# Start-up loads and weight preparation moved off ScalarE, and the probability-times-V matmuls regrouped, in a pre-norm attention and mixture-of-experts block

A Trainium2 kernel in raw Bass, reviewed for correctness before it was run.

## The reference

~~~python
import numpy as np
import jax
import jax.numpy as jnp
def _softmax(x, axis=-1):
    return jax.nn.softmax(x, axis=axis)
def _gelu(x):
    return jax.nn.gelu(x, approximate=True)
def _silu(x):
    return jax.nn.silu(x)
def _sigmoid(x):
    return jax.nn.sigmoid(x)
def _layernorm(x, axis=-1, eps=1e-05):
    m = jnp.mean(x, axis=axis, keepdims=True)
    v = jnp.var(x, axis=axis, keepdims=True)
    return (x - m) / jnp.sqrt(v + eps)
def _scatter_add(tgt, idx, src, axis=0):
    return tgt.at[idx].add(src)
def _segment_sum(src, seg, n):
    return jax.ops.segment_sum(src, seg, n)
kernel_name = 'mk_seq_preln_d1_jaxref_r8_0c5eb3'
def setup_inputs(seed: int=0):
    np.random.seed(seed)
    _w = jnp.asarray
    def _L0_attn_setup():
        import jax, jax.numpy as jnp
        import numpy as np
        WINDOW = 64
        def _block_local_attn(q, k, v, window):
            B, H, T, D = q.shape
            W = window
            nb = T // W
            scale = 1.0 / jnp.sqrt(jnp.asarray(D, q.dtype))
            qb = q.reshape(B, H, nb, W, D)
            kb = k.reshape(B, H, nb, W, D)
            vb = v.reshape(B, H, nb, W, D)
            kp = jnp.pad(kb, ((0, 0), (0, 0), (1, 0), (0, 0), (0, 0)))[:, :, :nb]
            vp = jnp.pad(vb, ((0, 0), (0, 0), (1, 0), (0, 0), (0, 0)))[:, :, :nb]
            k2 = jnp.concatenate([kp, kb], axis=3)
            v2 = jnp.concatenate([vp, vb], axis=3)
            i = jnp.arange(W)[:, None]
            j = jnp.arange(2 * W)[None, :]
            base = (j > i) & (j <= i + W)
            prev_ok = (jnp.arange(nb)[:, None] > 0) | (jnp.arange(2 * W)[None, :] >= W)
            mask = base[None, :, :] & prev_ok[:, None, :]
            scores = jnp.einsum('bhnqd,bhnkd->bhnqk', qb, k2) * scale
            scores = jnp.where(mask[None, None], scores, jnp.asarray(-1e+30, scores.dtype))
            p = jax.nn.softmax(scores, axis=-1)
            out = jnp.einsum('bhnqk,bhnkd->bhnqd', p, v2)
            return out.reshape(B, H, T, D)
        key = jax.random.key(seed)
        ks = jax.random.split(key, 5)
        B, T, C = (2, 1024, 128)
        s = 1.0 / np.sqrt(C)
        return {'x': jax.random.normal(ks[0], (B, T, C), dtype=jnp.float32), 'Wq': jax.random.normal(ks[1], (C, C), dtype=jnp.float32) * s, 'Wk': jax.random.normal(ks[2], (C, C), dtype=jnp.float32) * s, 'Wv': jax.random.normal(ks[3], (C, C), dtype=jnp.float32) * s, 'Wo': jax.random.normal(ks[4], (C, C), dtype=jnp.float32) * s}
    _L0_attn_in = _L0_attn_setup()
    def _L0_ffn_setup():
        import jax, jax.numpy as jnp
        import numpy as np
        H = 128
        M = 64
        E = 16
        TOP_K = 4
        N_GROUP = 4
        TOPK_GROUP = 2
        SCALE = 2.5
        B, S = (2, 128)
        def _gate(x2d, gate_kernel, gate_bias):
            n = x2d.shape[0]
            logits = jnp.dot(x2d.astype(jnp.float32), gate_kernel.astype(jnp.float32))
            scores = jax.nn.sigmoid(logits)
            scores_for_choice = scores + gate_bias
            group_scores = scores_for_choice.reshape(n, N_GROUP, E // N_GROUP)
            top2 = jax.lax.top_k(group_scores, k=2)[0]
            group_sum = jnp.sum(top2, axis=-1)
            group_idx = jax.lax.top_k(group_sum, k=TOPK_GROUP)[1]
            group_mask = jnp.zeros_like(group_sum).at[jnp.arange(n)[:, None], group_idx].set(1.0)
            score_mask = jnp.repeat(group_mask[:, :, None], E // N_GROUP, axis=2).reshape(n, E)
            masked_scores = jnp.where(score_mask > 0, scores_for_choice, 0.0)
            topk_weight, topk_idx = jax.lax.top_k(masked_scores, k=TOP_K)
            topk_weight = topk_weight / (jnp.sum(topk_weight, axis=-1, keepdims=True) + 1e-20)
            topk_weight = topk_weight * SCALE
            return (topk_idx, topk_weight)
        key = jax.random.key(seed)
        ks = jax.random.split(key, 9)
        sc_h = 1.0 / np.sqrt(H)
        sc_m = 1.0 / np.sqrt(M)
        return {'hidden_states': jax.random.normal(ks[0], (B, S, H), jnp.float32), 'gate_kernel': jax.random.normal(ks[1], (H, E), jnp.float32) * sc_h, 'gate_bias': jax.random.normal(ks[2], (E,), jnp.float32) * 0.01, 'w_gate': jax.random.normal(ks[3], (E, H, M), jnp.float32) * sc_h, 'w_up': jax.random.normal(ks[4], (E, H, M), jnp.float32) * sc_h, 'w_down': jax.random.normal(ks[5], (E, M, H), jnp.float32) * sc_m, 'sw_gate': jax.random.normal(ks[6], (H, 2 * M), jnp.float32) * sc_h, 'sw_up': jax.random.normal(ks[7], (H, 2 * M), jnp.float32) * sc_h, 'sw_down': jax.random.normal(ks[8], (2 * M, H), jnp.float32) * (1.0 / np.sqrt(2 * M))}
    _L0_ffn_in = _L0_ffn_setup()
    _d = {'L0_attn_x': _L0_attn_in['x'], 'L0_attn_Wq': _L0_attn_in['Wq'], 'L0_attn_Wk': _L0_attn_in['Wk'], 'L0_attn_Wv': _L0_attn_in['Wv'], 'L0_attn_Wo': _L0_attn_in['Wo'], 'L0_ffn_gate_kernel': _L0_ffn_in['gate_kernel'], 'L0_ffn_gate_bias': _L0_ffn_in['gate_bias'], 'L0_ffn_w_gate': _L0_ffn_in['w_gate'], 'L0_ffn_w_up': _L0_ffn_in['w_up'], 'L0_ffn_w_down': _L0_ffn_in['w_down'], 'L0_ffn_sw_gate': _L0_ffn_in['sw_gate'], 'L0_ffn_sw_up': _L0_ffn_in['sw_up'], 'L0_ffn_sw_down': _L0_ffn_in['sw_down']}
    _x0 = _d['L0_attn_x']
    _d['L0_attn_x'] = jax.random.normal(jax.random.fold_in(jax.random.key(seed), 1), (32, 256, 128), dtype=_x0.dtype)
    del _x0
    return _d
def reference(L0_attn_x, L0_attn_Wq, L0_attn_Wk, L0_attn_Wv, L0_attn_Wo, L0_ffn_gate_kernel, L0_ffn_gate_bias, L0_ffn_w_gate, L0_ffn_w_up, L0_ffn_w_down, L0_ffn_sw_gate, L0_ffn_sw_up, L0_ffn_sw_down):
    def _L0_attn_ref(x, Wq, Wk, Wv, Wo):
        import jax, jax.numpy as jnp
        import numpy as np
        WINDOW = 64
        def _block_local_attn(q, k, v, window):
            B, H, T, D = q.shape
            W = window
            nb = T // W
            scale = 1.0 / jnp.sqrt(jnp.asarray(D, q.dtype))
            qb = q.reshape(B, H, nb, W, D)
            kb = k.reshape(B, H, nb, W, D)
            vb = v.reshape(B, H, nb, W, D)
            kp = jnp.pad(kb, ((0, 0), (0, 0), (1, 0), (0, 0), (0, 0)))[:, :, :nb]
            vp = jnp.pad(vb, ((0, 0), (0, 0), (1, 0), (0, 0), (0, 0)))[:, :, :nb]
            k2 = jnp.concatenate([kp, kb], axis=3)
            v2 = jnp.concatenate([vp, vb], axis=3)
            i = jnp.arange(W)[:, None]
            j = jnp.arange(2 * W)[None, :]
            base = (j > i) & (j <= i + W)
            prev_ok = (jnp.arange(nb)[:, None] > 0) | (jnp.arange(2 * W)[None, :] >= W)
            mask = base[None, :, :] & prev_ok[:, None, :]
            scores = jnp.einsum('bhnqd,bhnkd->bhnqk', qb, k2) * scale
            scores = jnp.where(mask[None, None], scores, jnp.asarray(-1e+30, scores.dtype))
            p = jax.nn.softmax(scores, axis=-1)
            out = jnp.einsum('bhnqk,bhnkd->bhnqd', p, v2)
            return out.reshape(B, H, T, D)
        B, T, C = x.shape
        H = 16
        D = C // H
        q = (x @ Wq.T).reshape(B, T, H, D).transpose(0, 2, 1, 3)
        k = (x @ Wk.T).reshape(B, T, H, D).transpose(0, 2, 1, 3)
        v = (x @ Wv.T).reshape(B, T, H, D).transpose(0, 2, 1, 3)
        out = _block_local_attn(q, k, v, WINDOW)
        out = out.transpose(0, 2, 1, 3).reshape(B, T, C)
        return out @ Wo.T
    def _L0_ffn_ref(hidden_states, gate_kernel, gate_bias, w_gate, w_up, w_down, sw_gate, sw_up, sw_down):
        import jax, jax.numpy as jnp
        import numpy as np
        H = 128
        M = 64
        E = 16
        TOP_K = 4
        N_GROUP = 4
        TOPK_GROUP = 2
        SCALE = 2.5
        B, S = (2, 128)
        def _gate(x2d, gate_kernel, gate_bias):
            n = x2d.shape[0]
            logits = jnp.dot(x2d.astype(jnp.float32), gate_kernel.astype(jnp.float32))
            scores = jax.nn.sigmoid(logits)
            scores_for_choice = scores + gate_bias
            group_scores = scores_for_choice.reshape(n, N_GROUP, E // N_GROUP)
            top2 = jax.lax.top_k(group_scores, k=2)[0]
            group_sum = jnp.sum(top2, axis=-1)
            group_idx = jax.lax.top_k(group_sum, k=TOPK_GROUP)[1]
            group_mask = jnp.zeros_like(group_sum).at[jnp.arange(n)[:, None], group_idx].set(1.0)
            score_mask = jnp.repeat(group_mask[:, :, None], E // N_GROUP, axis=2).reshape(n, E)
            masked_scores = jnp.where(score_mask > 0, scores_for_choice, 0.0)
            topk_weight, topk_idx = jax.lax.top_k(masked_scores, k=TOP_K)
            topk_weight = topk_weight / (jnp.sum(topk_weight, axis=-1, keepdims=True) + 1e-20)
            topk_weight = topk_weight * SCALE
            return (topk_idx, topk_weight)
        orig_shape = hidden_states.shape
        x = hidden_states.reshape(-1, orig_shape[-1])
        topk_idx, topk_weight = _gate(x, gate_kernel, gate_bias)
        onehot = (topk_idx[:, :, None] == jnp.arange(E)[None, None, :]).astype(topk_weight.dtype)
        combine = jnp.einsum('nke,nk->ne', onehot, topk_weight)
        g = jnp.einsum('nh,ehm->enm', x, w_gate)
        u = jnp.einsum('nh,ehm->enm', x, w_up)
        inter = jax.nn.silu(g) * u
        y_e = jnp.einsum('enm,emh->enh', inter, w_down)
        y = jnp.einsum('ne,enh->nh', combine, y_e)
        shared = jnp.dot(jax.nn.silu(jnp.dot(x, sw_gate)) * jnp.dot(x, sw_up), sw_down)
        return (y + shared).reshape(orig_shape)
    x = L0_attn_x
    x = x + _L0_attn_ref(_layernorm(x, axis=-1), L0_attn_Wq, L0_attn_Wk, L0_attn_Wv, L0_attn_Wo)
    x = x + _L0_ffn_ref(_layernorm(x, axis=-1), L0_ffn_gate_kernel, L0_ffn_gate_bias, L0_ffn_w_gate, L0_ffn_w_up, L0_ffn_w_down, L0_ffn_sw_gate, L0_ffn_sw_up, L0_ffn_sw_down)
    return x
_drawn_inputs = setup_inputs
def setup_inputs(seed=0):
    import zlib
    import numpy as np
    out = dict(_drawn_inputs(seed))
    spreads = {}
    factors = {}
    for name, (base, spread) in spreads.items():
        noise = np.random.default_rng([zlib.crc32(name.encode()), seed]).standard_normal(out[name].shape)
        drawn = base * np.exp(spread * noise) if base else spread * noise
        out[name] = jnp.asarray(drawn.astype(out[name].dtype))
    for name, factor in factors.items():
        out[name] = (out[name] * factor).astype(out[name].dtype)
    return out
~~~

## The kernel before

This version passed the check below.

Parts that the change does not touch are left out, as marked.

~~~python
from collections import namedtuple
from contextlib import ExitStack
import concourse.bass as bass
from concourse import mybir
F32 = mybir.dt.float32
F32R = mybir.dt.float32r
BF16 = mybir.dt.bfloat16
ALU = mybir.AluOpType
ACT = mybir.ActivationFunctionType
AX_X = mybir.AxisListType.X
P = 128
B, T, C = 32, 256, 128
H, D, W = 16, 8, 64
E, M = 16, 64
TOP_K, N_GROUP, TOPK_GROUP, ROUTE_SCALE = 4, 4, 2, 2.5
EPS = 1e-5
Q_SCALE = float(D) ** -0.5
GB = 2
NG = B // GB
TOK = GB * T
NT = TOK // P
Q = 32
NQ = T // Q
NSB = GB * NQ
HG = H // 4
KW = W + Q
NU = NSB // 2
NP = E // 2
NF = NP + 1
assert NU == NP == 8
STEPS = 8
LN1 = 3
XT = 4
QP, KP, VP, VB = 5, 6, 6, 7
SC = 8
TR = 9
PV = 11
OE = 13
OT, ON, OW = 14, 15, 16
LN2 = 17
XT2 = 19
LG = 24
RT = 24
CT = 27
SH = 27
FF = 28
SP_BUFS = 4
DN = 29
YE = 37
RING = (3, 6)
EARLY, POST, WEIGHTS, LATE = range(4)
USES = sorted([(stage % STEPS, place, stage) for place, stages in (
    (EARLY, (VP, LG)), (LATE, (XT, QP, KP, XT2, XT2 + 4)),
    (POST, (OT, OT + 4, ON, ON + 4, OW, OW + 4)), (WEIGHTS, (CT,)))
    for stage in stages])
assert len({use[:2] for use in USES}) == len(USES)
SPLIT = ((LATE, XT), (LATE, XT2), (LATE, XT2 + 4))
LOOP_FIRST, LOOP_END = 6, NG
LAST_SLOT = NG - 1 + YE // STEPS
Slot = namedtuple("Slot", "n par fixed pair")
Use = namedtuple("Use", "bank before high")
Group = namedtuple("Group", "n par fixed")
def at(slot, s, stage, stride=1, count=1):
    for k in range(count):
        d = stage + k * stride
# ... lines 66 to 90 left out
def turn(g):
    return (g.n - g.par) * 8 + 16
def spread_turn(g, k):
    return 32 * (g.n * (NP // SP_BUFS) + k // SP_BUFS + 1)
CONSTS = {"ident": P, "headrow": 4, "grouprow": HG, "headcol": 32, "lower": N_GROUP * N_GROUP,
          "band": 2 * KW, "ident4": P, "spreadq": 4 * P}
CONST_AT, CONST_COLS = {}, 0
for _name, _cols in CONSTS.items():
    CONST_AT[_name] = CONST_COLS
    CONST_COLS += _cols
KEPT = CONST_AT["band"]
WQ, WK, WV, WO, GK = 0, C, 2 * C, 3 * C, 4 * C
WG = GK + E
WU = WG + NF * P
W_COLS = WU + NF * P
LOADS, FFN_LOADS = 5, 4
PREPARE = 7
ORDER_PER_SLOT = 5
ROUTING_DVE, ROUTING_POOL = 8, 5
NO_SCORE, GROUP_IN = -3.0e38, 2.0 ** 60
def preln_block_kernel(nc, x, w_att, gate_b, w_gu, w_down, sw_down, consts, out):
    with ExitStack() as ctx:
        def sb(name, shape, dt=F32):
            return ctx.enter_context(nc.sbuf_tensor(name, shape, dt))
        def sem(name):
            return ctx.enter_context(nc.semaphore(name))
        cst = sb("cst", [P, KEPT])
        w_hi = sb("w_hi", [P, W_COLS], F32R)
        w_lo = sb("w_lo", [P, W_COLS], F32R)
        wd = sb("wd", [P, NF, C])
        band = sb("band", [P, 2, KW], BF16)
        ident4 = sb("ident4", [P, P], BF16)
        bias_b = sb("bias_b", [P, E])
        holder = sb("holder", [P, 1])
        holder2 = sb("holder2", [P, 1])
        X = sb("X", [P, 2, NT, C])
# ... lines 127 to 154 left out
        OUT = sb("OUT", [P, 2, NT, C])
# ... lines 156 to 167 left out
        m8 = sb("m8", [P, NT, 9])
        m_out = sb("m_out", [P, NT, E + 4])
        kept = sb("kept", [P, NT, E])
        w_sum = sb("w_sum", [P, NT])
        comb = sb("comb", [P, NT, E])
        cT = sb("cT", [E, TOK])
        th = sb("th", [P, TOK])
        fa = sb("fa", [P, TOK])
        gate = sb("gate", [P, 2, TOK])
        tu = sb("tu", [P, 2, TOK])
        spread = sb("spread", [P, SP_BUFS, TOK])
        hh = sb("hh", [P, 2, TOK])
        hs = sb("hs", [P, TOK])
        gate2 = sb("gate2", [P, TOK])
        spare = probsT[:, :, :, :, :, :].rearrange("p b g t c q -> p (b g t c q)")
        stage = spare[:, 0:WG]
        cst_stage = spare[:, WG:WG + CONST_AT["spreadq"] - KEPT]
        ffn_stage = probsT[:, 1, :, :, :, :].rearrange("p g t c q -> p (g t c q)")[:, 0:W_COLS - WG]
        weights_t = nc.dram_tensor("weights_by_expert", (2, E, TOK), F32, kind="Internal").ap()
        PS = ctx.enter_context(nc.psum_tensor("PS", [P, 8, 512], F32))
        def const(name, rows=P):
            at_ = CONST_AT[name]
            if at_ >= KEPT:
                return cst_stage[0:rows, at_ - KEPT:at_ - KEPT + CONSTS[name]]
            return cst[0:rows, at_:at_ + CONSTS[name]]
        ident = const("ident")
        headrow = const("headrow")
        grouprow = const("grouprow")
        headcol = const("headcol")
        def by_lane(n):
            return stage[:, n:n + C].rearrange("p (g v d) -> p v g d", g=HG, v=4)
        def as_lanes(ap):
            return ap.rearrange("p (v g d) -> p v g d", v=4, g=HG)
        def tiles(ap):
            return ap.rearrange("p (n c) -> p n c", c=C)
# ... lines 203 to 258 left out
        x_t = x.rearrange("(g n p) c -> g p n c", n=NT, p=P)
        out_t = out.rearrange("(g n p) c -> g p n c", n=NT, p=P)
        def run_slots(eng, body):
            for n in range(LOOP_FIRST):
                body(Slot(n, n % 2, True, None))
            with eng.Fori(LOOP_FIRST // 2, LOOP_END // 2) as pair_of_slots:
                body(Slot(pair_of_slots * 2, 0, False, pair_of_slots))
                body(Slot(pair_of_slots * 2 + 1, 1, False, pair_of_slots))
            for n in range(LOOP_END, LAST_SLOT + 1):
                body(Slot(n, n % 2, True, None))
        block = ctx.enter_context(nc.Block())
        @block.sync
        def _(sp):
            sp.dma_start(X[:, 0, :, :], x_t[0]).then_inc(s_x[0], 16)
            sp.dma_start(cst[:, :], consts[:, 0:KEPT]).then_inc(s_w, 16)
            sp.dma_start(stage[:, 0:WG], w_att).then_inc(s_w, 16)
            sp.dma_start(wo[:, :], w_att[:, WO:WO + C]).then_inc(s_wf, 16)
            for rows in (slice(0, 64), slice(64, P)):
                sp.dma_start(cst_stage[rows, :], consts[0:64, KEPT:CONST_AT["spreadq"]]).then_inc(s_w, 16)
            sp.dma_start(bias_b[:, :], gate_b.partition_broadcast(P)).then_inc(s_w, 16)
            sp.dma_start(ffn_stage, w_gu).then_inc(s_wf, 16)
            sp.dma_start(wd[:, 0:NP, :], w_down.rearrange("(j p) c -> p j c", p=P)).then_inc(s_wf, 16)
            sp.dma_start(wd[:, NP, :], sw_down).then_inc(s_wf, 16)
            def load_x(sl, g):
                if not (g.fixed and g.n < 2):
                    taken(sp, slot_before(sl), XT % STEPS, LATE)
                sp.dma_start(X[:, g.par, :, :], x_t[g.n]).then_inc(s_x[g.par], 16)
            def spread_out(g, k):
                for e in range(2):
                    sp.dma_start(spread[M * e:M * e + M, k % SP_BUFS, :],
                                 weights_t[g.par, 2 * k + e].partition_broadcast(M)
                                 ).then_inc(s_spread[k % SP_BUFS], 16)
            def slot(sl):
                if not (sl.fixed and not 0 < sl.n < NG):
                    load_x(sl, Group(sl.n, sl.par, sl.fixed))
                for s in range(STEPS):
                    g, _ = at(sl, s, 25)
                    if g:
                        taken(sp, slot_before(sl), (OW + 4) % STEPS, POST)
                        if not (g.fixed and g.n < 2):
                            sp.wait_ge(s_st[g.par], turn(g) - 16)
                        sp.dma_start(OUT[:, g.par, :, :], H2[:, g.par, :, :]).then_inc(s_cp[g.par], 16)
                    g, _ = at(sl, s, 12)
                    if g:
                        if not (g.fixed and g.n < 2):
                            taken(sp, slot_before(sl), (OW + 4) % STEPS, POST)
                        sp.dma_start(X2[:, g.par, :, :], x_t[g.n]).then_inc(s_x2[g.par], 16)
                    g, _ = at(sl, s, CT)
                    if g:
                        taken(sp, sl, CT % STEPS, WEIGHTS)
                        sp.dma_start(weights_t[g.par], cT[:, :]).then_inc(s_wt, 16)
                        if not (g.fixed and g.n == 0):
                            sp.wait_ge(s_h, g.n * NP)
                        sp.wait_ge(s_wt, 16 * g.n + 16)
                        for k in range(SP_BUFS):
                            spread_out(g, k)
                    g, n = at(sl, s, FF + 1, 1, NP - SP_BUFS)
                    if g:
                        sp.wait_ge(s_h, g.n * NP + n + 1)
                        spread_out(g, n + SP_BUFS)
                    g, _ = at(sl, s, YE)
                    if g:
                        sp.wait_ge(s_y, g.n + 1)
                        sp.dma_start(out_t[g.n], OUT[:, g.par, :, :]).then_inc(s_st[g.par], 16)
            run_slots(sp, slot)
            for par in range(2):
                sp.wait_ge(s_st[par], 16 * NG // 2)
        @block.gpsimd
        def _(pool):
            tt = nc.gpsimd.tensor_tensor
            nc.gpsimd.memset(half_neg[:, :], -0.5).then_inc(s_pool, 1)
            nc.gpsimd.memset(eps[:, :], EPS).then_inc(s_pool, 1)
            nc.gpsimd.memset(gs[:, :, N_GROUP:N_GROUP + 8], NO_SCORE).then_inc(s_pool, 1)
            nc.gpsimd.memset(ms[:, :, E:E + 4], NO_SCORE).then_inc(s_pool, 1)
            nc.gpsimd.memset(m8[:, :, 0:1], 2e-20 * GROUP_IN).then_inc(s_pool, 1)
            pool.wait_ge(s_pool, 5)
            def slot(sl):
                for s in range(STEPS):
                    if sl.fixed and sl.n == 0 and s == PREPARE:
                        pool.wait_ge(s_cst, 3)
                        tt(w_lo[:, WG:W_COLS], ffn_stage, w_hi[:, WG:W_COLS].bitcast(F32),
                           ALU.subtract).then_inc(s_cst, 1)
                    if sl.fixed and sl.n == 0 and s == LN1 + 1:
                        pool.wait_ge(s_w, 16 * LOADS)
                        nc.gpsimd.tensor_scalar(bias2[:, :], bias_b[:, :], 2.0, 1.0, ALU.mult,
                                                ALU.add).then_inc(s_pool, 1)
                        nc.gpsimd.tensor_scalar(queryrow[:, :], headrow, Q_SCALE, 0.0, ALU.mult,
                                                ALU.add).then_inc(s_pool, 1)
                        tt(keyrow[:, :], grouprow[:, 0:2], grouprow[:, 2:4], ALU.add).then_inc(s_pool, 1)
                        pool.wait_ge(s_pool, 8)
                    g, _ = at(sl, s, LN1)
                    if g:
                        pool.wait_ge(s_mv1, g.n + 1)
                        wide = [P, NT, C]
                        tt(ve1[:, :], mv1[:, :, 1], eps[:, :], ALU.add).then_inc(s_rs1, 1)
                        tt(X[:, g.par, :, :], X[:, g.par, :, :], mv1[:, :, 0:1].broadcast_to(wide),
                           ALU.subtract).then_inc(s_xc, 1)
                        pool.wait_ge(s_rs1, 2 * g.n + 1)
                        tt(rs1[:, :], ve1[:, :], half_neg[:, :], ALU.pow).then_inc(s_rs1, 1)
                        pool.wait_ge(s_xc, g.n + 1)
                        pool.wait_ge(s_rs1, 2 * g.n + 2)
                        tt(X[:, g.par, :, :], X[:, g.par, :, :], rs1[:, :].unsqueeze(2).broadcast_to(wide),
                           ALU.mult).then_inc(s_xn1, 1)
                    g, k = at(sl, s, FF, 1, NP)
                    if g:
                        if not (g.fixed and g.n == 0 and k == 0):
                            pool.wait_ge(s_h, g.n * NP + k)
                        pool.wait_ge(s_gate, g.n * NP + k + 1)
                        pool.wait_ge(s_spread[k % SP_BUFS], spread_turn(g, k))
                        tt(gate2[:, :], gate[:, k % 2, :], spread[:, k % SP_BUFS, :], ALU.mult).then_inc(s_g2, 1)
                    g, part = at(sl, s, RT + 2)
                    if g:
                        pool.wait_ge(s_rt, g.n * ROUTING_DVE + 8)
                        tt(kept[:, :, :], ms[:, :, 0:E], m_out[:, :, 0:E], ALU.subtract).then_inc(s_rp, 1)
                        pool.wait_ge(s_rp, g.n * ROUTING_POOL + 5)
                        tt(comb[:, :, :], kept[:, :, :], w_sum[:, :].unsqueeze(2).broadcast_to([P, NT, E]),
                           ALU.mult).then_inc(s_cb, 1)
                    g, k = at(sl, s, FF, 1, NP)
                    if g:
                        pool.wait_ge(s_g2, g.n * NP + k + 1)
                        pool.wait_ge(s_tu, g.n * NF + k + 2)
                        tt(hh[:, k % 2, :], gate2[:, :], tu[:, k % 2, :], ALU.mult).then_inc(s_h, 1)
                    g, part = at(sl, s, RT, 1, 2)
                    if g:
# ... lines 383 to 385 left out
                    if g and part == 0:
                        taken(pool, sl, s, EARLY)
                        tt(sc3, th_r[:, :].rearrange("p (n e) -> p n e", n=NT),
                           bias2[:, :].unsqueeze(1).broadcast_to(full), ALU.add).then_inc(s_rp, 1)
                        pool.wait_ge(s_rp, n0 + 1)
                        tt(pair[:, :, 0:3], s4[:, :, 0:3], s4[:, :, 1:4], ALU.add)
                        tt(pair[:, :, 3:5], s4[:, :, 0:2], s4[:, :, 2:4], ALU.add)
                        tt(pair[:, :, 5:6], s4[:, :, 0:1], s4[:, :, 3:4], ALU.add).then_inc(s_rp, 1)
                    if g and part == 1:
                        pool.wait_ge(s_rt, g.n * ROUTING_DVE + 4)
                        tt(g_in[:, :, :], gs[:, :, 0:N_GROUP], g_out[:, :, 0:N_GROUP], ALU.subtract).then_inc(s_rp, 1)
                        pool.wait_ge(s_rp, n0 + 3)
                        tt(ms[:, :, 0:E].rearrange("p n (g e) -> p n g e", e=4),
                           sc3.rearrange("p n (g e) -> p n g e", e=4),
                           g_in[:, :, :].unsqueeze(3).broadcast_to([P, NT, N_GROUP, 4]), ALU.mult).then_inc(s_rp, 1)
                    g, b = at(sl, s, LN2, 4, GB)
                    if g:
                        turns = g.n * GB + b
                        pool.wait_ge(s_mv2, turns + 1)
                        wide = [P, 2, C]
                        tt(ve2[:, :], mv2[:, :, 1], eps[:, 0:2], ALU.add).then_inc(s_rs2, 1)
                        if b == 1:
                            taken(pool, sl, XT2 % STEPS, LATE)
                        elif not (g.fixed and g.n == 0):
                            taken(pool, slot_before(sl), (XT2 + 4) % STEPS, LATE)
                        tt(xn2[:, :, :], H2[:, g.par, 2 * b:2 * b + 2, :], mv2[:, :, 0:1].broadcast_to(wide),
                           ALU.subtract).then_inc(s_xc2, 1)
                        pool.wait_ge(s_rs2, 2 * turns + 1)
                        tt(rs2[:, :], ve2[:, :], half_neg[:, 0:2], ALU.pow).then_inc(s_rs2, 1)
                        pool.wait_ge(s_xc2, turns + 1)
                        pool.wait_ge(s_rs2, 2 * turns + 2)
                        tt(xn2[:, :, :], xn2[:, :, :], rs2[:, :].unsqueeze(2).broadcast_to(wide),
                           ALU.mult).then_inc(s_xn2, 1)
            run_slots(pool, slot)
        @block.scalar
        def _(act):
            def copy(dst, src, **kw):
                return nc.scalar.activation(dst, src, ACT.Copy, **kw)
            act.wait_ge(s_w, 16 * LOADS)
            copy(w_hi[:, WQ:WV], stage[:, WQ:WV])
            copy(as_lanes(w_hi[:, WV:WV + C]), by_lane(WV))
            copy(w_hi[:, WO:WG], stage[:, WO:WG]).then_inc(s_cst, 1)
            def slot(sl):
                for s in range(STEPS):
                    if sl.fixed and sl.n == 0 and s in (1, 2):
                        nc.scalar.activation(v_bd[:, s - 1, :, :, 1, :].rearrange("p n g f -> p (n g) f"),
                                             headcol.unsqueeze(1).broadcast_to([P, NSB * HG, 32]),
                                             ACT.Copy).then_inc(s_ones, 1)
                    if sl.fixed and sl.n == 0 and s == PREPARE:
                        act.wait_ge(s_wf, 16 * FFN_LOADS)
                        act.wait_ge(s_cst, 2)
                        copy(w_hi[:, WG:W_COLS], ffn_stage).then_inc(s_cst, 1)
                    g, _ = at(sl, s, LG)
                    if g:
                        side, bank = filled(act, sl, s, EARLY)
                        nc.scalar.activation(th_r[:, :], bank[:, 0:NT * E], ACT.Tanh,
                                             scale=0.5).then_inc(s_taken[side], 1)
                    g, k = at(sl, s, FF, 1, NP)
                    if g:
                        act.wait_ge(s_g, g.n * NF + k + 2)
                        nc.scalar.activation(th[:, :], PS[:, 4, :], ACT.Tanh, scale=0.5).then_inc(s_th, 1)
                        copy(gate[:, k % 2, :], PS[:, 4, :]).then_inc(s_gate, 1)
                    g, b = at(sl, s, ON, 4, GB)
                    if g:
                        side, bank = filled(act, sl, s, POST)
                        copy(oT[:, :], bank[:, 0:T]).then_inc(s_taken[side], 1)
                    g, _ = at(sl, s, CT)
                    if g:
                        side, bank = filled(act, sl, s, WEIGHTS)
                        if not (g.fixed and g.n == 0):
                            act.wait_ge(s_wt, 16 * g.n)
                        copy(cT[:, :], bank[0:E, :], scale=0.5 * ROUTE_SCALE).then_inc(s_taken[side], 1)
                    g, _ = at(sl, s, SH)
                    if g:
                        act.wait_ge(s_g, g.n * NF + 1)
                        if not (g.fixed and g.n == 0):
                            act.wait_ge(s_fa, g.n)
                        nc.scalar.activation(th[:, :], PS[:, 4, :], ACT.Tanh, scale=0.5).then_inc(s_th, 1)
                    g, _ = at(sl, s, XT)
                    if g:
                        side, bank = filled(act, sl, s, LATE)
                        copy(xT_hi[:, :], bank).then_inc(s_high[side], 1)
                    g, b = at(sl, s, XT2, 4, GB)
                    if g:
                        side, bank = filled(act, sl, s, LATE)
                        copy(x2_hi[:, g.par, T * b:T * b + T], bank[:, 0:T]).then_inc(s_high[side], 1)
                    g, u = at(sl, s, SC, 1, NU)
                    if g:
                        j0 = Q if u % 4 == 0 else 0
                        if u >= 2 or not (g.fixed and g.n == 0):
                            act.wait_ge(s_pt, g.n * NU + u - 1)
                        for rows in range(2):
                            act.wait_ge(s_m, 2 * (g.n * NU + u) + rows + 1)
                            for n in range(4):
                                tt, e = divmod(n, 2)
                                ins = nc.scalar.activation(
                                    probs[:, u % 2, tt, 2 * rows + e, j0:KW], PS[:, rows, n * KW + j0:n * KW + KW],
                                    ACT.Exp, bias=neg_max[:, rows, n:n + 1])
                            ins.then_inc(s_p, 1)
                    g, _ = at(sl, s, QP)
                    if g:
                        if g.fixed and g.n == 0:
                            act.wait_ge(s_pool, 8)
                        side, bank = filled(act, sl, s, LATE)
                        for v in range(4):
                            ins = copy(q_by_head[:, g.par, :, v, :], blocks(bank), scale=queryrow[:, v:v + 1])
                        ins.then_inc(s_taken[side], 1)
                    g, _ = at(sl, s, KP)
                    if g:
                        side, bank = filled(act, sl, s, LATE)
                        for e in range(2):
                            ins = copy(k_by_row[:, g.par, e, :], bank, scale=keyrow[:, e:e + 1])
                        ins.then_inc(s_taken[side], 1)
                    g, b = at(sl, s, OE, 4, GB)
                    if g:
                        act.wait_ge(s_o_ps, g.n * GB + b + 1)
                        copy(o_f[:, :, :], PS[:, 2, :].rearrange("p (j q) -> p j q", j=2)).then_inc(s_o, 1)
                    g, half = at(sl, s, VB, 1, 2)
                    if g:
                        if half == 0:
                            taken(act, slot_before(sl) if s == 0 else sl, VP % STEPS, EARLY)
                        for v in (2 * half, 2 * half + 1):
                            ins = copy(v_bd[:, g.par, :, :, 0, D * v:D * v + D].rearrange("p n g d -> p (n g) d"),
# ... lines 509 to 513 left out
        def _(dve):
# ... lines 515 to 573 left out
                        ins = v_.match_replace(m_out[:, n, :], m8[:, n, 1:9], ms[:, n, :], 0.0)
                    ins.then_inc(s_rt, 1)
                    v_.reciprocal(w_sum[:, :], w_sum[:, :]).then_inc(s_rt, 1)
            def slot(sl):
                order["done"] = 0 if sl.fixed or sl.par == 0 else order["done"]
                if not sl.fixed and sl.par == 1:
                    order["done"] = 0
                for s in range(STEPS):
                    if sl.fixed and sl.n == 0 and s == LN1 + 1:
                        dve.wait_ge(s_w, 16 * LOADS)
                        v_.tensor_copy(band[:, :, :], const("band").rearrange("p (a k) -> p a k", a=2))
                        v_.tensor_copy(ident4[:, :], const("ident4"))
                        dve.wait_ge(s_cst, 1)
                        v_.tensor_tensor(w_lo[:, WQ:WV], stage[:, WQ:WV], w_hi[:, WQ:WV].bitcast(F32), ALU.subtract)
                        v_.tensor_tensor(as_lanes(w_lo[:, WV:WV + C]), by_lane(WV),
                                         as_lanes(w_hi[:, WV:WV + C].bitcast(F32)), ALU.subtract)
                        v_.tensor_tensor(w_lo[:, WO:WG], stage[:, WO:WG], w_hi[:, WO:WG].bitcast(F32),
                                         ALU.subtract).then_inc(s_cst, 1)
                    if sl.fixed and sl.n == 0 and s == PREPARE:
                        dve.wait_ge(s_cst, 4)
                    g, u = at(sl, s, TR, 1, NU)
                    if g:
                        b, t0 = u // 4, 2 * (u % 4)
                        dve.wait_ge(s_p, 2 * (g.n * NU + u + 1))
                        c0 = 1 if u % 4 == 0 else 0
                        for tt in range(2):
                            ins = v_.transpose(
                                probsT[:, b, :, t0 + tt, c0:3, :].rearrange("p g c q -> p g (c q)"),
                                probs[:, u % 2, tt, :, c0 * Q:KW])
                        ins.then_inc(s_pt, 1)
                    g, _ = at(sl, s, VP)
                    if g:
                        side, bank = filled(dve, sl, s, EARLY)
                        if not (g.fixed and g.n == 0):
                            dve.wait_ge(s_vb, g.n)
                        v_.transpose(v_keys[:, :, :, :].rearrange("p n g d -> p (n g d)"), bank
                                     ).then_inc(s_taken[side], 1)
                    g, _ = at(sl, s, YE)
                    if g:
                        dve.wait_ge(s_dn, g.n + 1)
                        dve.wait_ge(s_cp[g.par], turn(g))
                        v_.tensor_tensor(OUT[:, g.par, :, :], tiles(PS[:, 7, :]), OUT[:, g.par, :, :],
                                         ALU.add).then_inc(s_y, 1)
                    g, _ = at(sl, s, LN1)
                    if g:
# ... lines 619 to 621 left out
                    if g:
                        dve.wait_ge(s_th, g.n * NF + k + 2)
                        dve.wait_ge(s_u, g.n * NF + k + 2)
                        v_.scalar_tensor_tensor(tu[:, k % 2, :], th[:, :], 1.0, PS[:, 5, :], ALU.add,
                                                ALU.mult).then_inc(s_tu, 1)
                    routing(sl, s, 2)
                    routing(sl, s, 3)
                    g, u = at(sl, s, SC, 1, NU)
                    for rows in range(2):
                        if g:
                            j0 = Q if u % 4 == 0 else 0
                            dve.wait_ge(s_s, 2 * (g.n * NU + u) + rows + 1)
                            src = PS[:, rows, 0:4 * KW].rearrange("p (n k) -> p n k", n=4)
                            v_.tensor_reduce(neg_max[:, rows, :], src[:, :, j0:KW],
# ... lines 636 to 642 left out
                    if g:
# ... lines 644 to 646 left out
                        v_.tensor_tensor(o_n[:, :, :].rearrange("p n (a v d) -> p (n a) v d", v=4, d=D),
                                         o_t[:, :, 0, :, :],
                                         o_rs[:, :, :].unsqueeze(3).broadcast_to([P, 8, 4, D]),
                                         ALU.mult).then_inc(s_taken[side], 1)
                    routing(sl, s, 6)
                    g, b = at(sl, s, OW, 4, GB)
                    if g:
# ... lines 654 to 657 left out
                        v_.tensor_tensor(H2[:, g.par, 2 * b:2 * b + 2, :], tiles(bank[:, 0:T]),
                                         X2[:, g.par, 2 * b:2 * b + 2, :], ALU.add).then_inc(s_taken[side], 1)
                    routing(sl, s, 7)
                    g, _ = at(sl, s, SH)
                    if g:
                        f = g.n * NF + 1
                        dve.wait_ge(s_th, f)
                        v_.scalar_tensor_tensor(fa[:, :], th[:, :], 1.0, PS[:, 4, :], ALU.add,
                                                ALU.mult).then_inc(s_fa, 1)
                        dve.wait_ge(s_fa, g.n + 1)
                        dve.wait_ge(s_u, f)
                        v_.scalar_tensor_tensor(hs[:, :], fa[:, :], 0.5, PS[:, 5, :], ALU.mult,
                                                ALU.mult).then_inc(s_tu, 1)
                    g, _ = at(sl, s, XT)
                    if g:
# ... lines 673 to 687 left out
        def _(pe):
# ... lines 689 to 693 left out
            def w2(n, cols=C):
                return w_hi[:, n:n + cols], w_lo[:, n:n + cols]
            pe.wait_ge(s_w, 16 * LOADS)
            def gate_up(g, j, f):
                if not (g.fixed and g.n == 0 and f == 0):
                    pe.wait_ge(s_tu, g.n * NF + f)
                x2 = x2_hi[:, g.par, :], x2_lo[:, g.par, :]
                if g.fixed and g.n == 0 and f == 0:
                    pe.wait_ge(s_cst, 4)
                    pe.wait_ge(s_wf, 16 * FFN_LOADS)
                if not (g.fixed and g.n * NP + f <= 1):
                    pe.wait_ge(s_gate, g.n * NP + max(f - 1, 0))
                exact3(PS[:, 4, :], *w2(WG + P * j), *x2).then_inc(s_g, 1)
                exact3(PS[:, 5, :], *w2(WU + P * j), *x2).then_inc(s_u, 1)
            def slot(sl):
                for s in range(STEPS):
                    if sl.fixed and sl.n == 0 and s == QP:
                        pe.wait_ge(s_cst, 2)
                    g, v = at(sl, s, PV, 1, NU)
                    if g:
                        b, p = divmod(v, 4)
                        if g.fixed and g.n == 0 and v == 0:
                            pe.wait_ge(s_ones, 2)
                        if v == 0:
                            pe.wait_ge(s_vb, g.n + 1)
                        if p == 0:
                            if not (g.fixed and g.n == 0 and b == 0):
                                pe.wait_ge(s_o, g.n * GB + b)
                        pe.wait_ge(s_pt, g.n * NU + 4 * b + min(p + 1, 3) + 1)
                        for kb in (2 * p, 2 * p + 1):
                            nq = min(3, NQ - kb)
                            for a in range(HG):
                                pt = probsT[:, b, a, :, :, :].rearrange("p t c q -> p (t c) q")
                                r0, c0 = 64 * (a % 2), T * (a // 2) + Q * kb
                                ins = mm(PS[r0:r0 + 64, 2, c0:c0 + Q * nq],
                                         v_bd[:, g.par, b * NQ + kb, a, :, :].rearrange("p k f -> p (k f)"),
                                         pt[:, 3 * kb + 2:3 * kb + 2 + 2 * nq - 1:2, :],
                                         start=(kb == 0 and a < 2), stop=(kb == NQ - 1), skip_group_check=True)
                        if p == 3:
                            ins.then_inc(s_o_ps, 1)
                    def free(place):
                        use = shared_use(sl, s, place)
                        if not (sl.fixed and use.before == 0):
                            pe.wait_ge(s_taken[use.bank], use.before)
                        return use.bank, PS[:, RING[use.bank], :]
                    g, _ = at(sl, s, VP)
                    if g:
                        side, bank = free(EARLY)
                        exact3(bank, *w2(WV), xT_hi[:, :], xT_lo[:, :]).then_inc(s_filled[side], 1)
                    g, _ = at(sl, s, LG)
                    if g:
                        side, bank = free(EARLY)
                        taken(pe, slot_before(sl), (XT2 + 4) % STEPS, LATE)
                        for n in range(NT):
                            r = slice(P * n, P * n + P)
                            ins = exact3(bank[:, E * n:E * n + E], x2_hi[:, g.par, r], x2_lo[:, g.par, r],
                                         *w2(GK, E))
                        ins.then_inc(s_filled[side], 1)
                    g, k = at(sl, s, FF, 1, NP)
# ... lines 753 to 755 left out
                    if g:
# ... lines 757 to 759 left out
                        if not (g.fixed and g.n == 0 and u == 0):
                            pe.wait_ge(s_p, 2 * (g.n * NU + u))
                        quarters = [slice(64 * rows, 64 * rows + 64) for rows in range(2)]
                        def hide(n0, n1, which, first, step, start):
# ... lines 764 to 788 left out
                    if g:
                        side, bank = free(POST)
                        pe.wait_ge(s_o, g.n * GB + b + 1)
                        for n in range(4):
                            half, j = divmod(n, 2)
# ... lines 794 to 803 left out
                    if g:
                        side, bank = free(POST)
                        taken(pe, slot_before(sl) if s == 0 else sl, (s - 1) % STEPS, POST)
                        if g.fixed and g.n == 0 and b == 0:
                            pe.wait_ge(s_wf, 16 * FFN_LOADS)
                        for half in range(2):
                            r = slice(P * half, P * half + P)
# ... lines 811 to 813 left out
                    if g:
                        side, bank = free(WEIGHTS)
                        pe.wait_ge(s_cb, g.n + 1)
                        for n in range(NT):
                            ins = nc.tensor.transpose(bank[0:E, P * n:P * n + P], comb[:, n, :], ident)
# ... lines 819 to 832 left out
                    if g:
                        side, bank = free(LATE)
                        pe.wait_ge(s_xn2, g.n * GB + b + 1)
                        for n in range(2):
                            ins = nc.tensor.transpose(bank[:, P * n:P * n + P], xn2[:, n, :], ident)
                        ins.then_inc(s_filled[side], 1)
                    g, _ = at(sl, s, XT)
                    if g:
                        side, bank = free(LATE)
                        pe.wait_ge(s_xn1, g.n + 1)
                        for n in range(NT):
                            ins = nc.tensor.transpose(bank[:, P * n:P * n + P], X[:, g.par, n, :], ident)
                        ins.then_inc(s_filled[side], 1)
                    g, k = at(sl, s, DN, 1, NP)
                    if g:
                        if k == 0 and not (g.fixed and g.n == 0):
                            pe.wait_ge(s_y, g.n)
                        pe.wait_ge(s_h, g.n * NP + k + 1)
                        if k == 1:
                            pe.wait_ge(s_tu, g.n * NF + 1)
                            for n in range(NT):
                                r = slice(P * n, P * n + P)
# ... lines 855 to 862 left out
def kernel(**inputs):
# ... lines 864 to 882 left out
    put("ident4", np.tile(np.eye(Q), 4))
    put("lower", np.tile((np.arange(N_GROUP)[None, :] < np.arange(N_GROUP)[:, None]).reshape(1, -1), (P, 1)))
# ... lines 885 to 894 left out
    args = [nc.dram_tensor(k, v.shape, _mybir.dt.from_np(v.dtype), kind="ExternalInput").ap()
            for k, v in arrays.items()]
    out = nc.dram_tensor("out", (B * T, C), _mybir.dt.float32, kind="ExternalOutput").ap()
# ... lines 898 to 901 left out
~~~

## The change

The change shortens the start of the kernel. Only the Q, K and V weights and the constants stay on the first load semaphore, while the router weights, FFN weights and gate bias go to a later one. The FFN weights get their own staging buffer, GpSimd splits them into high and low parts in slot 1, and GpSimd also fills the ones columns of `v_bd`, so ScalarE is free sooner. The eight small PV turns per group become four larger ones, at stages 12, 13, 16 and 17, each doing four key blocks once the transposes they need are done.

~~~diff
--- before.py
+++ after.py
@@ -33,9 +33,9 @@
 XT = 4
 QP, KP, VP, VB = 5, 6, 6, 7
 SC = 8
 TR = 9
-PV = 11
+PV = (12, 13, 16, 17)
 OE = 13
 OT, ON, OW = 14, 15, 16
 LN2 = 17
 XT2 = 19
@@ -102,10 +102,10 @@
 WQ, WK, WV, WO, GK = 0, C, 2 * C, 3 * C, 4 * C
 WG = GK + E
 WU = WG + NF * P
 W_COLS = WU + NF * P
-LOADS, FFN_LOADS = 5, 4
-PREPARE = 7
+LOADS, FFN_LOADS = 5, 6
+PREPARE = 4
 ORDER_PER_SLOT = 5
 ROUTING_DVE, ROUTING_POOL = 8, 5
 NO_SCORE, GROUP_IN = -3.0e38, 2.0 ** 60
 def preln_block_kernel(nc, x, w_att, gate_b, w_gu, w_down, sw_down, consts, out):
@@ -179,11 +179,11 @@
         hh = sb("hh", [P, 2, TOK])
         hs = sb("hs", [P, TOK])
         gate2 = sb("gate2", [P, TOK])
         spare = probsT[:, :, :, :, :, :].rearrange("p b g t c q -> p (b g t c q)")
-        stage = spare[:, 0:WG]
-        cst_stage = spare[:, WG:WG + CONST_AT["spreadq"] - KEPT]
-        ffn_stage = probsT[:, 1, :, :, :, :].rearrange("p g t c q -> p (g t c q)")[:, 0:W_COLS - WG]
+        stage = spare[:, 0:WO]
+        cst_stage = spare[:, WO:WO + CONST_AT["spreadq"] - KEPT]
+        ffn_stage = sb("ffn_stage", [P, W_COLS - GK])
         weights_t = nc.dram_tensor("weights_by_expert", (2, E, TOK), F32, kind="Internal").ap()
         PS = ctx.enter_context(nc.psum_tensor("PS", [P, 8, 512], F32))
         def const(name, rows=P):
             at_ = CONST_AT[name]
@@ -270,16 +270,17 @@
         @block.sync
         def _(sp):
             sp.dma_start(X[:, 0, :, :], x_t[0]).then_inc(s_x[0], 16)
             sp.dma_start(cst[:, :], consts[:, 0:KEPT]).then_inc(s_w, 16)
-            sp.dma_start(stage[:, 0:WG], w_att).then_inc(s_w, 16)
-            sp.dma_start(wo[:, :], w_att[:, WO:WO + C]).then_inc(s_wf, 16)
+            sp.dma_start(stage, w_att[:, 0:WO]).then_inc(s_w, 16)
             for rows in (slice(0, 64), slice(64, P)):
                 sp.dma_start(cst_stage[rows, :], consts[0:64, KEPT:CONST_AT["spreadq"]]).then_inc(s_w, 16)
-            sp.dma_start(bias_b[:, :], gate_b.partition_broadcast(P)).then_inc(s_w, 16)
-            sp.dma_start(ffn_stage, w_gu).then_inc(s_wf, 16)
+            sp.dma_start(wo[:, :], w_att[:, WO:WO + C]).then_inc(s_wf, 16)
+            sp.dma_start(ffn_stage[:, 0:E], w_att[:, GK:WG]).then_inc(s_wf, 16)
+            sp.dma_start(ffn_stage[:, E:W_COLS - GK], w_gu).then_inc(s_wf, 16)
             sp.dma_start(wd[:, 0:NP, :], w_down.rearrange("(j p) c -> p j c", p=P)).then_inc(s_wf, 16)
             sp.dma_start(wd[:, NP, :], sw_down).then_inc(s_wf, 16)
+            sp.dma_start(bias_b[:, :], gate_b.partition_broadcast(P)).then_inc(s_wf, 16)
             def load_x(sl, g):
                 if not (g.fixed and g.n < 2):
                     taken(sp, slot_before(sl), XT % STEPS, LATE)
                 sp.dma_start(X[:, g.par, :, :], x_t[g.n]).then_inc(s_x[g.par], 16)
@@ -333,20 +334,27 @@
             nc.gpsimd.memset(m8[:, :, 0:1], 2e-20 * GROUP_IN).then_inc(s_pool, 1)
             pool.wait_ge(s_pool, 5)
             def slot(sl):
                 for s in range(STEPS):
-                    if sl.fixed and sl.n == 0 and s == PREPARE:
+                    if sl.fixed and sl.n == 1 and s == PREPARE:
+                        pool.wait_ge(s_wf, 16 * FFN_LOADS)
+                        nc.gpsimd.tensor_scalar(bias2[:, :], bias_b[:, :], 2.0, 1.0, ALU.mult,
+                                                ALU.add).then_inc(s_pool, 1)
+                        nc.gpsimd.tensor_scalar(w_hi[:, GK:W_COLS], ffn_stage[:, :], 1.0, 0.0, ALU.mult,
+                                                ALU.add).then_inc(s_cst, 1)
+                        pool.wait_ge(s_pool, 8)
                         pool.wait_ge(s_cst, 3)
-                        tt(w_lo[:, WG:W_COLS], ffn_stage, w_hi[:, WG:W_COLS].bitcast(F32),
+                        tt(w_lo[:, GK:W_COLS], ffn_stage[:, :], w_hi[:, GK:W_COLS].bitcast(F32),
                            ALU.subtract).then_inc(s_cst, 1)
                     if sl.fixed and sl.n == 0 and s == LN1 + 1:
                         pool.wait_ge(s_w, 16 * LOADS)
-                        nc.gpsimd.tensor_scalar(bias2[:, :], bias_b[:, :], 2.0, 1.0, ALU.mult,
-                                                ALU.add).then_inc(s_pool, 1)
                         nc.gpsimd.tensor_scalar(queryrow[:, :], headrow, Q_SCALE, 0.0, ALU.mult,
                                                 ALU.add).then_inc(s_pool, 1)
                         tt(keyrow[:, :], grouprow[:, 0:2], grouprow[:, 2:4], ALU.add).then_inc(s_pool, 1)
-                        pool.wait_ge(s_pool, 8)
+                        for par in range(2):
+                            ones = headcol.unsqueeze(1).broadcast_to([P, NSB * HG, 32])
+                            tt(v_bd[:, par, :, :, 1, :].rearrange("p n g f -> p (n g) f"), ones, ones,
+                               ALU.mult).then_inc(s_ones, 1)
                     g, _ = at(sl, s, LN1)
                     if g:
                         pool.wait_ge(s_mv1, g.n + 1)
                         wide = [P, NT, C]
@@ -422,20 +430,11 @@
             def copy(dst, src, **kw):
                 return nc.scalar.activation(dst, src, ACT.Copy, **kw)
             act.wait_ge(s_w, 16 * LOADS)
             copy(w_hi[:, WQ:WV], stage[:, WQ:WV])
-            copy(as_lanes(w_hi[:, WV:WV + C]), by_lane(WV))
-            copy(w_hi[:, WO:WG], stage[:, WO:WG]).then_inc(s_cst, 1)
+            copy(as_lanes(w_hi[:, WV:WV + C]), by_lane(WV)).then_inc(s_cst, 1)
             def slot(sl):
                 for s in range(STEPS):
-                    if sl.fixed and sl.n == 0 and s in (1, 2):
-                        nc.scalar.activation(v_bd[:, s - 1, :, :, 1, :].rearrange("p n g f -> p (n g) f"),
-                                             headcol.unsqueeze(1).broadcast_to([P, NSB * HG, 32]),
-                                             ACT.Copy).then_inc(s_ones, 1)
-                    if sl.fixed and sl.n == 0 and s == PREPARE:
-                        act.wait_ge(s_wf, 16 * FFN_LOADS)
-                        act.wait_ge(s_cst, 2)
-                        copy(w_hi[:, WG:W_COLS], ffn_stage).then_inc(s_cst, 1)
                     g, _ = at(sl, s, LG)
                     if g:
                         side, bank = filled(act, sl, s, EARLY)
                         nc.scalar.activation(th_r[:, :], bank[:, 0:NT * E], ACT.Tanh,
@@ -484,9 +483,9 @@
                             ins.then_inc(s_p, 1)
                     g, _ = at(sl, s, QP)
                     if g:
                         if g.fixed and g.n == 0:
-                            act.wait_ge(s_pool, 8)
+                            act.wait_ge(s_pool, 7)
                         side, bank = filled(act, sl, s, LATE)
                         for v in range(4):
                             ins = copy(q_by_head[:, g.par, :, v, :], blocks(bank), scale=queryrow[:, v:v + 1])
                         ins.then_inc(s_taken[side], 1)
@@ -585,13 +584,9 @@
                         v_.tensor_copy(ident4[:, :], const("ident4"))
                         dve.wait_ge(s_cst, 1)
                         v_.tensor_tensor(w_lo[:, WQ:WV], stage[:, WQ:WV], w_hi[:, WQ:WV].bitcast(F32), ALU.subtract)
                         v_.tensor_tensor(as_lanes(w_lo[:, WV:WV + C]), by_lane(WV),
-                                         as_lanes(w_hi[:, WV:WV + C].bitcast(F32)), ALU.subtract)
-                        v_.tensor_tensor(w_lo[:, WO:WG], stage[:, WO:WG], w_hi[:, WO:WG].bitcast(F32),
-                                         ALU.subtract).then_inc(s_cst, 1)
-                    if sl.fixed and sl.n == 0 and s == PREPARE:
-                        dve.wait_ge(s_cst, 4)
+                                         as_lanes(w_hi[:, WV:WV + C].bitcast(F32)), ALU.subtract).then_inc(s_cst, 1)
                     g, u = at(sl, s, TR, 1, NU)
                     if g:
                         b, t0 = u // 4, 2 * (u % 4)
                         dve.wait_ge(s_p, 2 * (g.n * NU + u + 1))
@@ -708,29 +703,30 @@
             def slot(sl):
                 for s in range(STEPS):
                     if sl.fixed and sl.n == 0 and s == QP:
                         pe.wait_ge(s_cst, 2)
-                    g, v = at(sl, s, PV, 1, NU)
-                    if g:
-                        b, p = divmod(v, 4)
-                        if g.fixed and g.n == 0 and v == 0:
-                            pe.wait_ge(s_ones, 2)
-                        if v == 0:
+                    for turn_, stage in enumerate(PV):
+                        g, _ = at(sl, s, stage)
+                        if not g:
+                            continue
+                        b, later = divmod(turn_, 2)
+                        if turn_ == 0:
+                            if g.fixed and g.n == 0:
+                                pe.wait_ge(s_ones, 2)
                             pe.wait_ge(s_vb, g.n + 1)
-                        if p == 0:
-                            if not (g.fixed and g.n == 0 and b == 0):
-                                pe.wait_ge(s_o, g.n * GB + b)
-                        pe.wait_ge(s_pt, g.n * NU + 4 * b + min(p + 1, 3) + 1)
-                        for kb in (2 * p, 2 * p + 1):
+                        if not later and not (g.fixed and g.n == 0 and b == 0):
+                            pe.wait_ge(s_o, g.n * GB + b)
+                        pe.wait_ge(s_pt, g.n * NU + 4 * b + (4 if later else 3))
+                        for kb in range(4 * later, 4 * later + 4):
                             nq = min(3, NQ - kb)
                             for a in range(HG):
                                 pt = probsT[:, b, a, :, :, :].rearrange("p t c q -> p (t c) q")
                                 r0, c0 = 64 * (a % 2), T * (a // 2) + Q * kb
                                 ins = mm(PS[r0:r0 + 64, 2, c0:c0 + Q * nq],
                                          v_bd[:, g.par, b * NQ + kb, a, :, :].rearrange("p k f -> p (k f)"),
                                          pt[:, 3 * kb + 2:3 * kb + 2 + 2 * nq - 1:2, :],
                                          start=(kb == 0 and a < 2), stop=(kb == NQ - 1), skip_group_check=True)
-                        if p == 3:
+                        if later:
                             ins.then_inc(s_o_ps, 1)
                     def free(place):
                         use = shared_use(sl, s, place)
                         if not (sl.fixed and use.before == 0):
~~~

## The check

The check is the build for the chip, then a run in the instruction-level simulator with its race detector on. The run must end, and the outputs must be finite and agree with the reference within bounds. The ways it can end:

A. it passes
B. a data race: two accesses to the same memory (SBUF, PSUM or DRAM) that nothing orders, a PSUM bank conflict among them
C. a semaphore race: a wait that different increments can meet, or an increment or clear that is not ordered with a wait and can change what the wait sees
D. deadlock or hang: instructions wait on each other for ever, whether the build finds the cycle, the simulator stops, or the run times out
E. NaN or inf turns up in an output or on the way
F. wrong values: finite, but they differ from the reference by more than the check allows
G. a read of memory that was never written or still holds another tile's data, or an access out of bounds
H. the build refuses the kernel: no space, an operand or instruction that the hardware rules do not allow, or a check of the builder such as low-precision accumulation
I. the chip stops the program with an error

## The review, before the run

**Load semaphores, counted.** Every `dma_start` here adds 16 on completion.
- `s_wf` now gets six loads: `wo`, `ffn_stage[:, 0:E]`, `ffn_stage[:, E:...]`, two into `wd`, and `bias_b`. That makes 96, and its waiters ask for `16 * FFN_LOADS` = 96. This matches.
- `s_w` had five loads before: `cst`, `stage`, two `cst_stage` halves and `bias_b`, 80 in all with `LOADS` = 5.
- The change moves `bias_b` to `.then_inc(s_wf, 16)`. What is left on `s_w` is `cst`, `stage` and the two `rows` iterations, so 4 × 16 = 64.
- The constant line is now `LOADS, FFN_LOADS = 5, 6`, so every `wait_ge(s_w, 16 * LOADS)` still asks for 80.

The whole sync block is shown, and no other `s_w` increment appears in it. A hidden extra increment is implausible. The old version passed with waits for 80, and its visible loads already gave exactly 80. A sixth load would have left those waits passing on a partial set.

**Who stops.**
- ScalarE waits on `s_w` as its first act.
- TensorE waits on it before its slots.
- VectorE and GpSimd wait at slot 0, step `LN1 + 1` = 4, after the first layer-norm statistics.
- SP runs on to slot 2, where `load_x` waits for an `XT` evacuation that ScalarE and VectorE never make.

Nothing can raise `s_w` from 64 to 80, so the program never ends. This is the place that deserves the least trust.

**The rest, as if that count were right.**

- `s_cst`: ScalarE makes 1, VectorE 2, and GpSimd 3 and 4. GpSimd does not wait for 2 before its first increment. It does pass `pool.wait_ge(s_mv1, g.n + 1)` for group 1 at slot 1 step 3. VectorE posts that after its slot 0 step 4 work, which holds both the wait for 1 and the increment to 2. Safe.
- `s_pool`: five memsets, then `queryrow` and `keyrow` reach 7, which `act.wait_ge(s_pool, 7)` needs. `bias2` in slot 1 makes 8. Safe.
- `w_hi`/`w_lo` from `GK` on: LG of group 0 (slot 3 step 0) reads them before the explicit `s_cst` wait in `gate_up`. PE has already waited for `s_xn2`, which GpSimd posts in slot 2, after its slot 1 preparation. Ordered.
- `probsT` as staging: it now holds only `stage` (384 columns) and `cst_stage` (320). VectorE's slot 0 preparation follows ScalarE's reads through `s_cst` and precedes the first transpose in slot 1. Dropping `dve.wait_ge(s_cst, 4)` is sound because `ffn_stage` has its own memory.
- PV inputs: key block kb reads t = kb to kb+2. Blocks 0–3 reach t = 5, so three transposes; blocks 4–7 need four. `(4 if later else 3)` matches, and these are the same values the old turns at stages 12, 13, 16 and 17 waited for.
- PSUM bank 2: the turns fall at steps 4, 5, 0 and 1, so groups do not interleave. The `s_o` waits before each first turn remain, and the `start` flags are unchanged. `s_o_ps` still rises twice per group, now at the OE stages 13 and 17.
- `probsT` and `v_bd` reuse: the last PV turn is at stage 17, earlier than the old 18. The PE-order chains through SC and VP still cover it.
- `v_bd` ones: `ones * ones` equals `headcol` for a 0/1 mask, and `s_ones` still reaches 2.
- `w_hi[:, WO:GK]` is no longer written. OW has a separate `wo` tile, so it should be unread.
- SBUF: `ffn_stage` adds 2320 × 4 = 9280 bytes per partition. A rough total is near 196 KB, below the about 208 KiB that the Trainium skill's SBUF page gives as usable.
- Shadowing: `stage` in the PE loop is local and harmless.

Chances: A 2%, B 1%, C 1%, D 92%, E 0.5%, F 1%, G 0.5%, H 2%, I 0%.

Forecast: D

## The result

The version deadlocked.

~~~text
DeadlockException: Deadlock detected!
simulate(): machine quiescent with 27 timeline(s) still parked — deadlock:
  core 0 I-1397: parked on SemWait { wait: SyncWait { sync_type: semaphore, id: 100, ant_name: Some("first_weights_loaded"), wait_mode: sem_ge_imm, wait_value: Some(80), wait_reg: None }, receive_overhead_ns: 8 }
  core 0 I-1398: parked on DeviceAcquire { device: Engine { engine: Activation, component: WAIT_STAGE }, role: OTHER, parts: DeviceParts { mask: 65535, mode: 0 } }
  core 0 I-1400: parked on DeviceAcquire { device: Engine { engine: Activation, component: WAIT_STAGE }, role: OTHER, parts: DeviceParts { mask: 65535, mode: 0 } }
  core 0 I-1402: parked on DeviceAcquire { device: Engine { engine: Activation, component: WAIT_STAGE }, role: OTHER, parts: DeviceParts { mask: 65535, mode: 0 } }
  core 0 I-2827: parked on SemWait { wait: SyncWait { sync_type: semaphore, id: 100, ant_name: Some("first_weights_loaded"), wait_mode: sem_ge_imm, wait_value: Some(80), wait_reg: None }, receive_overhead_ns: 7 }
  core 0 I-2828: parked on DeviceAcquire { device: Engine { engine: DVE, component: WAIT_STAGE }, role: OTHER, parts: DeviceParts { mask: 65535, mode: 0 } }
  core 0 I-2830: parked on DeviceAcquire { device: Engine { engine: DVE, component: WAIT_STAGE }, role: OTHER, parts: DeviceParts { mask: 65535, mode: 0 } }
  core 0 I-2831: parked on DeviceAcquire { device: Engine { engine: DVE, component: WAIT_STAGE }, role: OTHER, parts: DeviceParts { mask: 65535, mode: 0 } }
  core 0 I-2833: parked on DeviceAcquire { device: Engine { engine: DVE, component: WAIT_STAGE }, role: OTHER, parts: DeviceParts { mask: 65535, mode: 0 } }
  core 0 I-2835: parked on DeviceAcquire { device: Engine { engine: DVE, component: WAIT_STAGE }, role: OTHER, parts: DeviceParts { mask: 65535, mode: 0 } }
  core 0 I-2837: parked on DeviceAcquire { device: Engine { engine: DVE, component: WAIT_STAGE }, role: OTHER, parts: DeviceParts { mask: 65535, mode: 0 } }
  core 0 I-2839: parked on DeviceAcquire { device: Engine { engine: DVE, component: WAIT_STAGE }, role: OTHER, parts: DeviceParts { mask: 65535, mode: 0 } }
  core 0 I-2841: parked on DeviceAcquire { device: Engine { engine: DVE, component: WAIT_STAGE }, role: OTHER, parts: DeviceParts { mask: 65535, mode: 0 } }
  core 0 I-2848: parked on DeviceAcquire { device: Engine { engine: DVE, component: ISSUE_QUEUE }, role: OTHER, parts: DeviceParts { mask: 65535, mode: 0 } }
  core 0 I-423: parked on SemWait { wait: SyncWait { sync_type: semaphore, id: 100, 
~~~

## The repair

A later version passed the same check. Against the failing version:

~~~diff
--- before.py
+++ after.py
@@ -97,19 +97,19 @@
 CONST_AT, CONST_COLS = {}, 0
 for _name, _cols in CONSTS.items():
     CONST_AT[_name] = CONST_COLS
     CONST_COLS += _cols
 KEPT = CONST_AT["band"]
 WQ, WK, WV, WO, GK = 0, C, 2 * C, 3 * C, 4 * C
 WG = GK + E
 WU = WG + NF * P
 W_COLS = WU + NF * P
-LOADS, FFN_LOADS = 5, 6
+LOADS, FFN_LOADS = 4, 6
 PREPARE = 4
 ORDER_PER_SLOT = 5
 ROUTING_DVE, ROUTING_POOL = 8, 5
 NO_SCORE, GROUP_IN = -3.0e38, 2.0 ** 60
 def preln_block_kernel(nc, x, w_att, gate_b, w_gu, w_down, sw_down, consts, out):
     with ExitStack() as ctx:
         def sb(name, shape, dt=F32):
             return ctx.enter_context(nc.sbuf_tensor(name, shape, dt))
         def sem(name):
~~~

## Why

The fault is one constant that the change left alone. SP's opening block is plain code with no wait ahead of it, so the supply of `s_w` can be counted.

- **Before:** `cst`, `stage`, two trips of the `for rows in` loop and `bias_b`, five loads of 16, make 80.
- **After:** the `bias_b` load reads `.then_inc(s_wf, 16)`. That leaves `cst`, `stage` and the two `cst_stage` halves on `s_w`, which is 4 × 16 = 64.

The demand did not follow. The edited line `LOADS, FFN_LOADS = 5, 6` raises only the second number, so every `16 * LOADS` is still 80. `FFN_LOADS` itself is right: `wo`, two pieces of `ffn_stage`, two pieces of `wd` and `bias_b` are six loads, or 96.

In code order, SP issues its four `s_w` loads unconditionally and they bring the semaphore to 64. The waiters stand before any other work that could help:

- `act.wait_ge(s_w, 16 * LOADS)` is ScalarE's first instruction.
- `pe.wait_ge(s_w, 16 * LOADS)` comes before TensorE's slots.
- VectorE and GpSimd wait at slot 0, step `LN1 + 1`.

No later code printed here raises `s_w`. This is therefore not a cycle of engines holding one another. It is a wait for an increment that nobody issues, and the instructions behind each such wait queue up.

The message fits. I-1397 and I-2827 are parked on `first_weights_loaded` with `wait_value: Some(80)`. The entries listed after I-1397 are queued at the Activation wait stage, and those after I-2827 at the DVE stages. A third entry, I-423, is parked on semaphore 100 as well, but the text is cut there. The line that names the semaphore is left out. Among the weight-load waits shown, though, 80 is what `16 * LOADS` gives, while `16 * FFN_LOADS` gives 96.

The repair is one line, `LOADS, FFN_LOADS = 4, 6`, which makes each wait ask for 64. This cures the fault and does not merely silence the check. 64 is the full count of the four loads, so a passed wait still means that `cst`, `stage` and both `cst_stage` halves have landed. The data that left that semaphore is covered elsewhere. `bias_b` is read for `bias2` after `pool.wait_ge(s_wf, 16 * FFN_LOADS)`. The router weights go into `ffn_stage`, which GpSimd reads behind that same wait. `wo` was on `s_wf` already.

Everything else in the change stands unaltered in the version that passed: the four PV turns, the GpSimd weight split and ones fill, the separate `ffn_stage`, and the lowered `s_pool` wait. Those lines have nothing to do with the fault, and within this check they hold.

The evidence does not show the final semaphore value, since the message prints only what was awaited. It also does not show where SP and TensorE stood, because the list is cut off.

## On a chip

It would hang on the chip too, not run: by the code, semaphore `s_w` gets 64 and ScalarE, TensorE, VectorE and GpSimd wait for 80. The Trainium skill's page on debugging hangs lists an unsatisfiable set of semaphore waits among the usual causes of a kernel hang, and such a run ends in the execution timeout.

## The review in hindsight

The review was right, in letter and in cause. The deciding step was counting supply and demand on `s_w` separately: "What is left on `s_w` is `cst`, `stage` and the two `rows` iterations, so 4 × 16 = 64", set against a constant "still" asking for 80. The tool printed that same 80.

It also weighed an unseen fifth increment and called it implausible. It argued from the old version, whose visible loads already met 80 exactly.

Its checks of the other changed parts agree with the repaired version, which differs only in the constant and passed, though a pass does not confirm each reason.

## What to carry to other kernels

When a load moves from one semaphore to another, recount both: the giving one loses 16 per load just as the receiving one gains it, and each wait constant must follow. List the increments by walking the issuing code, loop trips included, rather than trusting a count constant whose neighbour was edited. A wait set above the total that is ever posted starves every engine behind it even though no two engines wait on each other. Before lowering such a wait, check that each buffer whose load was moved is now read behind the other semaphore's full count.
